# A change to a kernel

A Trainium2 kernel in raw Bass for eight cores. Each change is traced through the code before it is run; then its result is given, and at the end why.

## The inputs

The reference program's inputs, by name, type and shape, before any split over the cores:

~~~text
x: float32 [4, 512, 512]
ctx_1024: float32 [4, 512, 256]
L0_xattn_in_proj_w: float32 [512, 256]
L0_xattn_conv_w: float32 [512, 4]
L0_xattn_conv_b: float32 [512]
L0_xattn_x_proj_w: float32 [48, 512]
L0_xattn_dt_proj_w: float32 [512, 16]
L0_xattn_dt_proj_b: float32 [512]
L0_xattn_A_log: float32 [512, 16]
L0_xattn_D: float32 [512]
L0_ffn_lut: float32 [16]
L0_ffn_gate_idx: int32 [1376, 512]
L0_ffn_up_idx: int32 [1376, 512]
L0_ffn_down_idx: int32 [512, 1376]
~~~

## The kernel

This version passes the check below. Parts that the changes do not touch are left out, as marked.

~~~python
from contextlib import ExitStack
import concourse.bass as bass
import concourse.mybir as mybir
ALU = mybir.AluOpType
ACT = mybir.ActivationFunctionType
AX = mybir.AxisListType
F32 = mybir.dt.float32
F16 = mybir.dt.float16
I32 = mybir.dt.int32
I16 = mybir.dt.int16
P = 128
EPS = 1e-5
INTER = 1376
CORES = 8
def mamba_ffn(nc, ctx_t, x_gate, x_own, win_t, conv_w, conv_b, xproj_t, dt_t, dt_b, a_log, d_skip, lut_rep, shape_c,
              idx_gu, idx_dn, out):
    DM, L = ctx_t.shape
    DI = win_t.shape[1]
    DS = a_log.shape[1]
    DR = dt_t.shape[0]
    KC = conv_w.shape[1]
    NX = xproj_t.shape[1]
    TO, HID = x_own.shape
    ET, KM, TT, ST = DI // P, DM // P, TO // P, HID // P
    OWN = L - TO
    NLUT = 16
    NPAIR = NLUT // 2
    HALF = P // 2
    KG = HID // HALF
    JT = -(-INTER // P)
    NH = 2 * JT
    JD = 5
    NS = NH + JD
    TREE = JT - JD
    GRP = 2
    NGRP = DS // GRP
    DEC_RING = 3
    FAR, EVEN = 2, 6
    HSLOTS = 4
    YSLOTS = 3
    RING = 4
    ACT_LINES = (5, 3, 1, 6, 2, 4, 0)
    LINES = len(ACT_LINES)
    PLANES = NLUT // 2
    def rows(j):
        return min(P, INTER - j * P)
    def width(s):
        return KG * rows(s // 2) if s < NH else 2 * HID
    def gu_col(s):
        return sum(width(t) for t in range(s))
    def units(s):
        return [(c, min(512, width(s) - c)) for c in range(0, width(s), 512)]
    def unit_no(s):
        return sum(len(units(t)) for t in range(s))
    b_d = nc.dram_tensor("b_scratch", [DS, L], F32, kind="Internal").ap()
    ctx = ExitStack()
    with ctx:
        def sem(name):
            return ctx.enter_context(nc.semaphore(name))
        def sb(name, shape, dt=F32, stack=ctx):
            return stack.enter_context(nc.sbuf_tensor(name, shape, dt))
        bank = [ctx.enter_context(nc.psum_tensor(f"bank{i}", [P, 512], F32)) for i in range(8)]
# ... lines 63 to 66 left out
        x1 = sb("x1", [P, TT, HID])
        gz = sb("gz", [P, TT, DI])
        acc_d = sb("acc_d", [P, TT, DI])
        z_t = sb("z_t", [P, TT, DI])
        ct = sb("ct", [P, TT, DS])
# ... lines 72 to 76 left out
        ident, stripe = consts[:, 0:P], consts[:, P:2 * P]
# ... lines 78 to 81 left out
        lut_d = sb("lut_d", [P, NPAIR])
        lut_hi16 = sb("lut_hi16", [P, NPAIR], F16)
        lut_hi = sb("lut_hi", [P, NPAIR])
        lut_lo = sb("lut_lo", [P, NPAIR])
        table = sb("table", [P, PLANES, P], F16)
        lut_i = sb("lut_i", [P, 2], I32)
        sc = sb("sc", [P, 8])
        out_scale, tanh_scale = sc[:, 0:1], sc[:, 1:2]
        half = sb("half", [P, ST])
        neg_ident = sb("neg_ident", [P, P], F16)
        stats = sb("stats", [P, ST, 6])
        mv = sb("mv", [P, ST, 2])
        zsc = sb("zsc", [P, 4, ST])
        stats2 = sb("stats2", [P, TT, 6])
        mv2 = sb("mv2", [P, TT, 2])
        nsc = sb("nsc", [P, 4, TT])
        zn = x1[:].rearrange("p a (b t) -> p (a b) t", t=TO)
        z_tanh = z_t[:].rearrange("p a (b t) -> p (a b) t", t=TO)
        with ExitStack() as before:
            ctx_sb = sb("ctx_sb", [P, KM, L], stack=before)
            win_sb = sb("win_sb", [P, KM, DI], stack=before)
            xpad = sb("xpad", [P, ET, L + KC - 1], stack=before)
            conv_diag = sb("conv_diag", [P, 2, KC, P], stack=before)
            warm = sb("warm", [P, 512], F16, stack=before)
            d_diag = sb("d_diag", [P, ET, P], stack=before)
# ... lines 107 to 120 left out
        wd_hi, wd_lo = wd[:, :, 0, :], wd[:, :, 1, :]
# ... lines 122 to 129 left out
        xn = sb("xn", [P, TT, KG, 2, HALF])
        xt_hi = sb("xt_hi", [P, KG, TO], F16)
        xt_lo = sb("xt_lo", [P, KG, TO], F16)
        g_tanh = sb("g_tanh", [P, RING, TO])
        q_gate = sb("q_gate", [P, RING, TO])
        h_hi = sb("h_hi", [P, JT, TO], F16)
        sb("under_planes", [P, PLANES * KG * P - TT * HID * 2 - KG * TO - 2 * RING * TO - JT * TO // 2])
        out_sb = sb("out_sb", [P, TT, HID])
        h_lo = sb("h_lo", [P, JT, TO], F16)
        names = """warm_ready ctx_loaded win_loaded cw_loaded vec_loaded consts_loaded lut_loaded xg_loaded proj_loaded
            x_loaded
            idxd_loaded half_ready pad_zero setup_act diag_ready lut_step table_ready xp_ready xpad_ready v_ready
            vh_ready u_ready xdbl_ready xdbl_copied dt_ready abs_ready relu_ready exp_ready w_ready t_ready ln_ready
            lnt_ready delta_ready du_ready ctt_ready ct_ready ud_ready ud_copied zstat zpow zn_ready ztanh_ready
            gz_ready gzt_ready gz_copied b_stored idx_cast planes_ready unit_ready unit_copied db_done dec_done scan_done
            ht_ready yp_ready y_even y_odd merged accd_done x1_ready fin_stat npow xn_ready xnt_ready xhi_ready
            xsub_ready xlo_ready negi_ready
            bit0_ready masks_ready pairs_act line_seven picked level wdhi_ready wdlo_ready gu_ready tanh_ready q_ready
            hs_ready hhi_ready hlo_ready dn_ready out_ready out_stored""".split()
        S = {name: sem(name) for name in names}
        idx_loaded = [sem(f"idx_loaded{i}") for i in range(2)]
        conv_step = [sem(f"conv_step{i}") for i in range(2)]
        b_loaded = [sem(f"b_loaded{i}") for i in range(2)]
        block = ctx.enter_context(nc.Block())
        DEC_BANK = (0, 1, 2)
        CONV_BANK = (7, 3, 4, 5)
        CONV_PE = 2
        XP_ORDER = (2, 3, 0, 1)
        U_ORDER = (0, 2, 3, 1)
        WARM = 14
        GU_BANK = (7, 0, 1, 2)
        OUT_BANK = (3, 4)
        TURN_BANK = (3, 4)
        DECAY_BANK = (5, 6, 7)
        IN_SCAN = 2
        SCAN_STEPS = [min(NS, IN_SCAN + (n * (NS - IN_SCAN)) // (DS - 1)) for n in range(DS + 1)]
        assert SCAN_STEPS[DS] == NS
        GATES = ((), (0,), (1, 2), (3, 4), (5, 6), (7, 8), (9,), (10,))
        assert TREE == 6 and [j for g in GATES for j in g] == list(range(JT))
        def idx_count(s):
            return sum(16 if t < NH else 32 for t in range(s % 2, s + 1, 2))
        def decay_bank(n, et):
            return bank[DECAY_BANK[(n * ET + et) % DEC_RING]]
        @block.sync
        def _(sp):
            def load_idx(s):
                if s >= 2:
                    sp.wait_ge(S["idx_cast"], s - 1)
                if s < NH:
                    w = width(s)
                    sp.dma_start(idx_in[:, s % 2, 0:w], idx_gu[:, gu_col(s):gu_col(s) + w])\
                        .then_inc(idx_loaded[s % 2], 16)
                else:
                    j = s - NH
                    for side in range(2):
                        sp.dma_start(idx_in[side * HALF:(side + 1) * HALF, s % 2, :].rearrange("p (a h) -> p a h", a=2),
                                     idx_dn[:, j * HID:(j + 1) * HID].rearrange("(a p) h -> p a h", a=2))\
                            .then_inc(idx_loaded[s % 2], 16)
            sp.dma_start(ctx_sb[:], ctx_t.rearrange("(k p) l -> p k l", p=P)).then_inc(S["ctx_loaded"], 16)
            sp.dma_start(win_sb[:], win_t.rearrange("(k p) e -> p k e", p=P)).then_inc(S["win_loaded"], 16)
            sp.dma_start(xg_sb[:], x_gate.rearrange("(s p) h -> p s h", p=P)).then_inc(S["xg_loaded"], 16)
            sp.dma_start(xproj_sb[:], xproj_t.rearrange("(t p) k -> p t k", p=P)).then_inc(S["proj_loaded"], 16)
            sp.dma_start(dt_sb[:], dt_t).then_inc(S["proj_loaded"], 16)
            load_idx(0)
            load_idx(1)
            load_idx(2)
            load_idx(3)
            sp.wait_ge(S["xdbl_copied"], 1)
            sp.dma_start(b_d, xdbl[DR:DR + DS, :]).then_inc(S["b_stored"], 16)
            sp.wait_ge(S["b_stored"], 16)
            sp.wait_ge(S["u_ready"], ET)
            sp.wait_ge(S["zn_ready"], ST)
            sp.wait_ge(S["ctt_ready"], 1)
            for g in range(NGRP):
                if g >= 2:
                    for s in range(SCAN_STEPS[(g - 2) * GRP], SCAN_STEPS[(g - 1) * GRP]):
                        if s + 2 < NS:
                            load_idx(s + 2)
                    sp.wait_ge(S["db_done"], (g - 1) * GRP)
                sp.dma_start(b_rows[:, g % 2], b_d[g * GRP:(g + 1) * GRP, :].partition_broadcast(P))\
                    .then_inc(b_loaded[g % 2], 16)
            for s in range(SCAN_STEPS[DS - 2 * GRP], NS - 2):
                load_idx(s + 2)
            sp.wait_ge(S["idx_cast"], NS)
            sp.dma_start(out_sb[:], x_own.rearrange("(c p) h -> p c h", p=P)).then_inc(S["x_loaded"], 16)
            for tt in range(TT):
                sp.wait_ge(S["out_ready"], tt + 1)
                sp.dma_start(out[tt * P:(tt + 1) * P, :], out_sb[:, tt, :]).then_inc(S["out_stored"], 16)
            sp.wait_ge(S["out_stored"], TT * 16)
        @block.gpsimd
        def _(pool):
            pool.memset(half[:], -0.5).then_inc(S["half_ready"], 1)
            for et in range(ET):
                pool.memset(xpad[:, et, 0:KC - 1], 0.0).then_inc(S["pad_zero"], 1)
            pool.wait_ge(S["consts_loaded"], 16)
            pool.tensor_scalar(neg_ident[:], ident, -1.0, 1.0, ALU.mult, ALU.mult).then_inc(S["negi_ready"], 1)
            pool.wait_ge(S["zstat"], ST + 3)
            pool.wait_ge(S["half_ready"], 1)
            pool.tensor_tensor(zsc[:, 2, :], zsc[:, 0, :], half[:], ALU.pow).then_inc(S["zpow"], 1)
            pool.wait_ge(S["zpow"], 1)
            pool.tensor_scalar(zsc[:, 3, :], zsc[:, 2, :], 0.5, 1.0, ALU.mult, ALU.mult).then_inc(S["zpow"], 1)
            pool.wait_ge(S["zpow"], 2)
            for st in range(ST):
                pool.tensor_scalar(zn[:, st, :], xg_sb[:, st, 0:TO], zsc[:, 1, st:st + 1], zsc[:, 3, st:st + 1],
                                   ALU.add, ALU.mult).then_inc(S["zn_ready"], 1)
            pool.dma_start(idx_d[:], idx_dn[:, JD * HID:].rearrange("p (j h) -> p j h", j=TREE)).then_inc(S["idxd_loaded"], 16)
            def state(n):
                g = n // GRP
                if n == 1:
                    pool.wait_ge(S["db_done"], 1)
                else:
                    pool.wait_ge(S["planes_ready"], PLANES * SCAN_STEPS[n - 1])
                if n % GRP == 0:
                    pool.wait_ge(b_loaded[g % 2], 16 * (g // 2 + 1))
                if n >= HSLOTS:
                    pool.wait_ge(S["ht_ready"], (n - HSLOTS + 1) * TT)
                pool.tensor_tensor(h[:, n % HSLOTS], du[:],
                                   b_rows[:, g % 2, n % GRP:n % GRP + 1, :].to_broadcast([P, ET, L]),
                                   ALU.mult).then_inc(S["db_done"], 1)
            def add(n):
                pool.wait_ge(S["yp_ready"], (n + 1) * TT)
                if n == 0:
                    pool.wait_ge(S["ud_copied"], TT)
                if n % 2 == 0:
                    if n >= 2:
                        pool.wait_ge(S["y_even"], 16 * (n // 2))
                    pool.dma_start(acc_d[:], y_part[:, n % YSLOTS], accum_op=ALU.add).then_inc(S["y_even"], 16)
                else:
                    if n >= 5:
                        pool.wait_ge(S["y_odd"], 16 * ((n - 3) // 2))
                    pool.dma_start(z_t[:], y_part[:, n % YSLOTS], accum_op=ALU.add).then_inc(S["y_odd"], 16)
            def merge():
                pool.wait_ge(S["yp_ready"], (DS - 1) * TT)
                pool.wait_ge(S["planes_ready"], PLANES * NS)
                pool.wait_ge(S["y_odd"], 16 * (DS // 2 - 2))
                pool.tensor_tensor(z_t[:], z_t[:], y_part[:, (DS - 2) % YSLOTS], ALU.add).then_inc(S["merged"], 1)
                pool.wait_ge(S["merged"], 1)
                pool.wait_ge(S["y_even"], 16 * (DS // 2 - 1))
                pool.tensor_tensor(acc_d[:], acc_d[:], z_t[:], ALU.add).then_inc(S["merged"], 1)
            for n in range(1, DS):
                if n == DS - 1:
                    add(n - 2)
                state(n)
                if 2 <= n < DS - 1 and n != 3:
                    add(n - 2)
            merge()
            pool.wait_ge(S["fin_stat"], 4)
            pool.tensor_tensor(nsc[:, 2, :], nsc[:, 0, :], half[:, 0:TT], ALU.pow).then_inc(S["npow"], 1)
            pool.wait_ge(S["npow"], 1)
            pool.tensor_scalar(nsc[:, 3, :], nsc[:, 2, :], 256.0, 1.0, ALU.mult, ALU.mult).then_inc(S["npow"], 1)
        @block.scalar
        def _(act):
            act.dma_start(cw[:], conv_w.rearrange("(t p) k -> p t k", p=P)).then_inc(S["cw_loaded"], 16)
            act.dma_start(consts[:], shape_c).then_inc(S["consts_loaded"], 16)
            act.dma_start(lut_in[:], lut_rep).then_inc(S["lut_loaded"], 16)
            with nc.allow_non_contiguous_dma(reason="512 numbers each"):
                for i, v in enumerate((conv_b, dt_b, d_skip)):
                    act.dma_start(vec[:, i, :], v.rearrange("(t p) -> p t", p=P)).then_inc(S["vec_loaded"], 16)
            act.dma_start(neg_a[:], a_log.rearrange("(t p) n -> p t n", p=P)).then_inc(S["vec_loaded"], 16)
            def copy_units(s):
                for i, (c, w) in enumerate(units(s)):
                    k = unit_no(s) + i
                    act.wait_ge(S["unit_ready"], k + 1)
                    if s < NH:
                        act.copy(w_gu[:, gu_col(s) + c:gu_col(s) + c + w], bank[DEC_BANK[k % 3]][:, 0:w])\
                            .then_inc(S["unit_copied"], 1)
                    else:
                        r = slice(i * HALF, (i + 1) * HALF)
                        act.copy(wd_hi[r, s - NH, :], bank[DEC_BANK[k % 3]][0:HALF, :])
                        act.copy(wd_lo[r, s - NH, :], bank[DEC_BANK[k % 3]][HALF:P, :]).then_inc(S["unit_copied"], 1)
            def cast(s):
                act.wait_ge(idx_loaded[s % 2], idx_count(s))
                if s >= 2:
                    act.wait_ge(S["planes_ready"], (s - 1) * PLANES)
                w = width(s)
                act.activation(idx_s[:, s % 2, 0:w], idx_in[:, s % 2, 0:w], ACT.Identity, bias=below)\
                    .then_inc(S["idx_cast"], 1)
            def decay(r):
                n, et = r // ET, r % ET
                if r >= DEC_RING:
                    act.wait_ge(S["scan_done"], r - DEC_RING + 1)
                if n == 0:
                    act.wait_ge(S["delta_ready"], et + 1)
                act.activation(decay_bank(n, et)[:], delta[:, et, :], ACT.Exp,
                               scale=neg_a[:, et, n:n + 1]).then_inc(S["dec_done"], 1)
            def weigh(n):
                m = n - YSLOTS
                if n == 0:
                    act.wait_ge(S["ct_ready"], 1)
                if n == 1:
                    act.wait_ge(S["gz_ready"], 1)
                    part = z_t
                else:
# ... lines 323 to 395 left out
            def lines(j):
                act.wait_ge(S["bit0_ready"], j + 1)
                if j < 2:
                    act.wait_ge(S["ht_ready"], (DS - 2 + 2 * j) * TT)
                for k in ACT_LINES:
                    if j >= 2 and k == 6:
# ... lines 402 to 408 left out
            def high_down(j):
                act.wait_ge(S["level"], j + 1)
                if j == 0:
                    act.wait_ge(S["scan_done"], DS * ET)
                    act.wait_ge(S["merged"], 2)
                act.copy(wd_hi[:, JD + j, :], pair[:, j % 2, 0, :]).then_inc(S["wdhi_ready"], 1)
            def gate(j):
                r = rows(j)
                act.wait_ge(S["gu_ready"], j + 1)
                if j >= RING:
                    act.wait_ge(S["q_ready"], j - RING + 1)
                act.activation(g_tanh[0:r, j % RING, :], bank[GU_BANK[j % 4]][0:r, 0:TO], ACT.Tanh,
                               scale=tanh_scale[0:r, :]).then_inc(S["tanh_ready"], 1)
            def high_h(j):
                r = rows(j)
                act.wait_ge(S["hs_ready"], j + 1)
                act.copy(h_hi[0:r, j, :], q_gate[0:r, j % RING, :]).then_inc(S["hhi_ready"], 1)
            lines(0)
            lines(1)
            for g in range(KG // 2):
                act.wait_ge(S["xnt_ready"], g + 1)
                act.copy(xt_hi[:, 2 * g:2 * g + 2, :], bank[3 + g][:].rearrange("p (a t) -> p a t", t=TO))\
                    .then_inc(S["xhi_ready"], 1)
            for g in range(KG // 2):
                act.wait_ge(S["xsub_ready"], g + 1)
                act.copy(xt_lo[:, 2 * g:2 * g + 2, :], bank[3 + g][:].rearrange("p (a t) -> p a t", t=TO))\
                    .then_inc(S["xlo_ready"], 1)
            for j in range(TREE):
                for i in GATES[j]:
                    gate(i)
                high_down(j)
                if j:
                    for i in GATES[j - 1]:
                        high_h(i)
                if j + 2 < TREE:
                    lines(j + 2)
# ... lines 445 to 451 left out
        def _(dve):
# ... lines 453 to 461 left out
            dve.tensor_reduce(sc[:, 2:3], lut_in[:, NLUT // 2:], AX.X, ALU.max, apply_absolute_value=True)\
                .then_inc(step, 1)
            dve.wait_ge(step, 1)
            dve.tensor_scalar(sc[:, 3:4], sc[:, 2:3], 1e-12, None, ALU.max).then_inc(step, 1)
            dve.wait_ge(step, 2)
            dve.tensor_scalar(lut_i[:, 0:1], sc[:, 3:4].bitcast(I32), 0x7F800000, None, ALU.bitwise_and)\
                .then_inc(step, 1)
            dve.wait_ge(step, 3)
            dve.tensor_scalar(lut_i[:, 1:2], lut_i[:, 0:1], -1.0, float(0x7F000000), ALU.mult, ALU.add)\
                .then_inc(step, 1)
            dve.wait_ge(step, 4)
            dve.tensor_scalar(lut_s[:], lut_in[:], lut_i[:, 1:2].bitcast(F32), 2.0 ** 10, ALU.mult, ALU.mult)\
                .then_inc(step, 1)
            dve.tensor_scalar(tanh_scale, lut_i[:, 0:1].bitcast(F32), 2.0 ** -19, None, ALU.mult).then_inc(step, 1)
            dve.tensor_scalar(sc[:, 4:5], lut_i[:, 0:1].bitcast(F32), lut_i[:, 0:1].bitcast(F32), None, ALU.mult)\
                .then_inc(step, 1)
            dve.wait_ge(step, 7)
            dve.tensor_scalar(out_scale, sc[:, 4:5], lut_i[:, 0:1].bitcast(F32), 2.0 ** -5, ALU.mult, ALU.mult)\
                .then_inc(step, 1)
            twos = lut_all.rearrange("p (j two) -> p j two", two=2)
            dve.tensor_tensor(lut_d[:], twos[:, :, 1], twos[:, :, 0], ALU.subtract).then_inc(step, 1)
# ... lines 483 to 493 left out
            def planes(s):
                w = width(s)
                dve.wait_ge(S["idx_cast"], s + 1)
                if s >= 2:
                    dve.wait_ge(S["unit_ready"], unit_no(s - 1))
                for q in range(PLANES):
                    dve.tensor_scalar(plane[:, s % 2, q, 0:w], idx_s[:, s % 2, 0:w], float(q), None,
                                      ALU.is_equal).then_inc(S["planes_ready"], 1)
# ... lines 502 to 522 left out
            for st in range(ST):
                dve.bn_stats(stats[:, st, :], xg_sb[:, st, :]).then_inc(S["zstat"], 1)
            dve.wait_ge(S["zstat"], ST)
            for st in range(ST):
                m = dve.bn_aggr(mv[:, st, :], stats[:, st, :])
            m.then_inc(S["zstat"], 1)
            dve.wait_ge(S["zstat"], ST + 1)
            dve.tensor_scalar(zsc[:, 0, :], mv[:, :, 1], EPS, None, ALU.add).then_inc(S["zstat"], 1)
            dve.tensor_scalar(zsc[:, 1, :], mv[:, :, 0], -1.0, None, ALU.mult).then_inc(S["zstat"], 1)
            planes(1)
            for et in range(ET):
                dve.wait_ge(S["exp_ready"], et + 1)
                dve.tensor_scalar(du[:, et, :], v_half[:, et, :], 1.0, None, ALU.add).then_inc(S["w_ready"], 1)
                dve.wait_ge(S["w_ready"], et + 1)
                dve.scalar_tensor_tensor(v_half[:, et, :], du[:, et, :], 1.0, v_half[:, et, :],
                                         ALU.subtract, ALU.subtract).then_inc(S["t_ready"], 1)
            for et in range(ET):
                dve.wait_ge(S["t_ready"], et + 1)
# ... lines 541 to 556 left out
            dve.wait_ge(b_loaded[0], 16)
            dve.tensor_tensor(h[:, 0], du[:], b_rows[:, 0, 0:1, :].to_broadcast([P, ET, L]), ALU.mult)\
                .then_inc(S["db_done"], 1)
            def scans(n):
                dve.wait_ge(S["db_done"], n + 1)
                for et in range(ET):
                    dve.wait_ge(S["dec_done"], n * ET + et + 1)
                    dve.tensor_tensor_scan(h[:, n % HSLOTS, et, :], decay_bank(n, et)[:],
                                           h[:, n % HSLOTS, et, :], 0.0, ALU.mult, ALU.add).then_inc(S["scan_done"], 1)
            def last_output(n):
                dve.wait_ge(S["merged"], 2)
                dve.wait_ge(S["ct_ready"], 1)
                for tt in range(TT):
                    dve.wait_ge(S["ht_ready"], n * TT + tt + 1)
                    dve.scalar_tensor_tensor(acc_d[:, tt, :], bank[TURN_BANK[tt]][:], ct[:, tt, n:n + 1],
                                             acc_d[:, tt, :], ALU.mult, ALU.add).then_inc(S["accd_done"], 1)
            dve.wait_ge(S["ztanh_ready"], 1)
            dve.scalar_tensor_tensor(zn, z_tanh, 1.0, zn, ALU.add, ALU.mult).then_inc(S["gz_ready"], 1)
            for n in range(DS):
                scans(n)
                for s in range(SCAN_STEPS[n], SCAN_STEPS[n + 1]):
                    planes(s)
            def lowest_bit(j):
                if j == 0:
                    dve.wait_ge(S["idxd_loaded"], 16)
                    dve.wait_ge(S["db_done"], DS)
                if j >= 2:
                    dve.wait_ge(S["pairs_act"], (j - 1) * LINES)
                dve.tensor_scalar(bit0[:, j % 2, :], idx_d[:, j, :], 1, None, ALU.bitwise_and)\
                    .then_inc(S["bit0_ready"], 1)
            def line_seven(j):
                dve.wait_ge(S["bit0_ready"], j + 1)
                if j < 2:
                    dve.wait_ge(S["ht_ready"], (DS - 2 + 2 * j) * TT)
                else:
                    dve.wait_ge(S["picked"], 2 * (j - 2) + 1)
                dve.tensor_scalar(pair[:, j % 2, NPAIR - 1, :], bit0[:, j % 2, :], lut_d[:, NPAIR - 1:NPAIR],
                                  lut_all[:, NLUT - 2:NLUT - 1], ALU.mult, ALU.add).then_inc(S["line_seven"], 1)
            def low_down(j):
                dve.wait_ge(S["wdhi_ready"], j + 1)
                dve.tensor_tensor(wd_lo[:, JD + j, :], pair[:, j % 2, 0, :], wd_hi[:, JD + j, :], ALU.subtract)\
                    .then_inc(S["wdlo_ready"], 1)
            def mask(j, i):
                if j >= 1:
                    if i < 2:
                        dve.wait_ge(S["picked"], 2 * (j - 1) + i + 1)
                    else:
                        dve.wait_ge(S["level"], j)
                dve.tensor_scalar(bits[:, i, :], idx_d[:, j, :], 2 << i, None, ALU.bitwise_and)\
                    .then_inc(S["masks_ready"], 1)
            def select(j):
                dve.wait_ge(S["pairs_act"], (j + 1) * LINES)
                dve.wait_ge(S["line_seven"], j + 1)
                for i, inc in ((0, S["picked"]), (1, S["picked"]), (2, S["level"])):
                    k = NPAIR >> (i + 1)
                    dst = pair[:, j % 2].rearrange("p (k two r) w -> p k two r w", two=2, r=1 << i)
                    dve.wait_ge(S["masks_ready"], 3 * j + i + 1)
                    if i:
                        dve.wait_ge(S["picked"], 2 * j + i)
                    dve.copy_predicated(dst[:, :, 0, 0, :], bits[:, i:i + 1, :].to_broadcast([P, k, HID]),
                                        dst[:, :, 1, 0, :]).then_inc(inc, 1)
                    if i == 0 and j + 2 < TREE:
                        lowest_bit(j + 2)
                        line_seven(j + 2)
                    if i and j + 1 < TREE:
                        mask(j + 1, i - 1)
            def gate(j):
                r = rows(j)
                dve.wait_ge(S["tanh_ready"], j + 1)
                if j >= RING:
                    dve.wait_ge(S["hlo_ready"], j - RING + 1)
                dve.scalar_tensor_tensor(q_gate[0:r, j % RING, :], g_tanh[0:r, j % RING, :], 1.0,
                                         bank[GU_BANK[j % 4]][0:r, 0:TO], ALU.add, ALU.mult).then_inc(S["q_ready"], 1)
                dve.wait_ge(S["q_ready"], j + 1)
                dve.scalar_tensor_tensor(q_gate[0:r, j % RING, :], bank[GU_BANK[j % 4]][0:r, TO:2 * TO], 2.0 ** -42,
                                         q_gate[0:r, j % RING, :], ALU.mult, ALU.mult).then_inc(S["hs_ready"], 1)
            def low_h(j):
                r = rows(j)
                dve.wait_ge(S["hhi_ready"], j + 1)
                dve.tensor_tensor(h_lo[0:r, j, :], q_gate[0:r, j % RING, :], h_hi[0:r, j, :], ALU.subtract)\
                    .then_inc(S["hlo_ready"], 1)
            lowest_bit(0)
            line_seven(0)
            last_output(DS - 1)
            lowest_bit(1)
            line_seven(1)
            dve.wait_ge(S["accd_done"], TT)
            dve.wait_ge(S["gzt_ready"], TT)
            dve.wait_ge(S["gz_copied"], TT)
            for tt in range(TT):
                dve.tensor_tensor(x1[:, tt], acc_d[:, tt], gz[:, tt], ALU.mult).then_inc(S["x1_ready"], 1)
            dve.wait_ge(S["x_loaded"], 16)
            for tt in range(TT):
                dve.wait_ge(S["x1_ready"], TT + tt)
                dve.tensor_tensor(x1[:, tt], x1[:, tt], out_sb[:, tt], ALU.add).then_inc(S["x1_ready"], 1)
                if tt == 0:
                    for i in range(3):
                        mask(0, i)
                dve.wait_ge(S["x1_ready"], TT + tt + 1)
                m = dve.bn_stats(stats2[:, tt, :], x1[:, tt, :])
            m.then_inc(S["fin_stat"], 1)
            dve.wait_ge(S["fin_stat"], 1)
            for tt in range(TT):
                m = dve.bn_aggr(mv2[:, tt, :], stats2[:, tt, :])
            m.then_inc(S["fin_stat"], 1)
            dve.wait_ge(S["fin_stat"], 2)
            dve.tensor_scalar(nsc[:, 0, :], mv2[:, :, 1], EPS, None, ALU.add).then_inc(S["fin_stat"], 1)
            dve.tensor_scalar(nsc[:, 1, :], mv2[:, :, 0], -1.0, None, ALU.mult).then_inc(S["fin_stat"], 1)
            dve.wait_ge(S["npow"], 2)
            dve.wait_ge(S["unit_ready"], unit_no(NS))
            for tt in range(TT):
                dve.tensor_scalar(xn[:, tt], x1[:, tt].rearrange("p (g w) -> p g w", w=HALF).unsqueeze(2)
                                  .broadcast_to([P, KG, 2, HALF]), nsc[:, 1, tt:tt + 1], nsc[:, 3, tt:tt + 1],
                                  ALU.add, ALU.mult).then_inc(S["xn_ready"], 1)
            select(0)
            mask(1, 2)
            low_down(0)
            for j in range(1, TREE):
                select(j)
                for i in GATES[j]:
                    gate(i)
                if j + 1 < TREE:
                    mask(j + 1, 2)
                low_down(j)
                for i in GATES[j - 1]:
                    low_h(i)
            for j in range(TREE, TREE + 2):
                for i in GATES[j]:
                    gate(i)
                for i in GATES[j - 1]:
                    low_h(i)
            low_h(JT - 1)
            for tt in range(TT):
                dve.wait_ge(S["dn_ready"], tt + 1)
                dve.scalar_tensor_tensor(out_sb[:, tt, :], bank[OUT_BANK[tt]][:], out_scale, x1[:, tt, :],
                                         ALU.mult, ALU.add).then_inc(S["out_ready"], 1)
        @block.tensor
        def _(pe):
            def decode(s):
                for i, (c, w) in enumerate(units(s)):
                    k = unit_no(s) + i
                    if k >= 3:
                        pe.wait_ge(S["unit_copied"], k - 2)
                    for q in range(PLANES):
                        if i == 0:
                            pe.wait_ge(S["planes_ready"], s * PLANES + q + 1)
                        if s == 0 and i == 0:
                            pe.wait_ge(S["table_ready"], 2 * q + 2)
                        m = pe.matmul(bank[DEC_BANK[k % 3]][:, 0:w], table[:, q, :], plane[:, s % 2, q, c:c + w],
                                      start=(q == 0), stop=(q == PLANES - 1))
                    m.then_inc(S["unit_ready"], 1)
            pe.wait_ge(S["warm_ready"], 1)
            for _ in range(WARM):
# ... lines 710 to 733 left out
            for et in range(ET):
                if et < CONV_PE:
                    pe.wait_ge(S["vh_ready"], 2 * U_ORDER.index(et) + 2)
                pe.matmul(bank[CONV_BANK[et]][:], dt_sb[:, et * P:(et + 1) * P], xdbl[0:DR, :],
                          start=True, stop=True).then_inc(S["dt_ready"], 1)
            for tt in range(TT):
                m = pe.transpose(bank[6][:, tt * NX:(tt + 1) * NX], xdbl[:, OWN + tt * P:OWN + (tt + 1) * P],
# ... lines 741 to 751 left out
            def turn_gate(tt):
                pe.wait_ge(S["gz_ready"], 1)
                pe.wait_ge(S["ud_copied"], tt + 1)
                for st in range(ST):
                    m = pe.transpose(bank[TURN_BANK[tt]][:, st * P:(st + 1) * P], zn[:, st, tt * P:(tt + 1) * P], ident)
                m.then_inc(S["gzt_ready"], 1)
            def turn(n):
                for tt in range(TT):
                    if n == 0:
                        pe.wait_ge(S["gz_copied"], tt + 1)
                    else:
                        pe.wait_ge(S["yp_ready"], (n - 1) * TT + tt + 1)
                    for et in range(ET):
                        if tt == 0:
                            pe.wait_ge(S["scan_done"], n * ET + et + 1)
                        m = pe.transpose(bank[TURN_BANK[tt]][:, et * P:(et + 1) * P],
                                         h[:, n % HSLOTS, et, OWN + tt * P:OWN + (tt + 1) * P], ident)
                    m.then_inc(S["ht_ready"], 1)
            for tt in range(TT):
                turn_gate(tt)
            for n in range(DS):
                turn(n)
                for s in range(SCAN_STEPS[n], SCAN_STEPS[n + 1]):
                    decode(s)
            pe.wait_ge(S["accd_done"], TT)
            pe.wait_ge(S["xn_ready"], TT)
            for g in range(KG // 2):
                for i in range(2 * TT):
                    a, tt = i // TT, i % TT
                    m = pe.matmul(bank[3 + g][:, i * P:(i + 1) * P],
                                  xn[:, tt, 2 * g + a].rearrange("p two w -> p (two w)"), ident, is_transpose=True,
                                  start=(i == 0), stop=(i == 2 * TT - 1))
                m.then_inc(S["xnt_ready"], 1)
            pe.wait_ge(S["negi_ready"], 1)
            for g in range(KG // 2):
                pe.wait_ge(S["xhi_ready"], g + 1)
                pe.matmul(bank[3 + g][:], neg_ident[:], xt_hi[:, 2 * g:2 * g + 2, :].rearrange("p a t -> p (a t)"),
                          start=False, stop=True, skip_group_check=True).then_inc(S["xsub_ready"], 1)
            def gate_up(j):
                r = rows(j)
                if j == 0:
                    pe.wait_ge(S["unit_copied"], unit_no(NS))
                if j >= 4:
                    pe.wait_ge(S["hs_ready"], j - 3)
                for part in range(2):
                    c0 = gu_col(2 * j + part)
                    for g in range(KG):
                        if j == 0 and part == 0:
                            pe.wait_ge(S["xlo_ready"], g // 2 + 1)
                        for i, v in enumerate((xt_hi, xt_lo)):
                            m = pe.matmul(bank[GU_BANK[j % 4]][0:r, part * TO:(part + 1) * TO],
                                          w_gu[:, c0 + g * r:c0 + (g + 1) * r], v[:, g, :],
                                          start=(g == 0 and i == 0), stop=(g == KG - 1 and i == 1))
                m.then_inc(S["gu_ready"], 1)
            def down(j):
                r = rows(j)
                pe.wait_ge(S["hlo_ready"], j + 1)
                if j >= JD:
                    pe.wait_ge(S["wdlo_ready"], j - JD + 1)
                if j == 0:
                    pe.wait_ge(S["xlo_ready"], KG // 2)
                for tt in range(TT):
                    toks = slice(tt * P, (tt + 1) * P)
                    for i, (v, w) in enumerate(((h_hi, wd_hi), (h_lo, wd_hi), (h_hi, wd_lo))):
                        m = pe.matmul(bank[OUT_BANK[tt]][:], v[0:r, j, toks], w[0:r, j, :],
                                      start=(j == 0 and i == 0), stop=(j == JT - 1 and i == 2))
                    if j == JT - 1:
                        m.then_inc(S["dn_ready"], 1)
            for j in range(JT):
                gate_up(j)
                if j >= 4:
                    down(j - 4)
            for j in range(JT - 4, JT):
                down(j)
def build(nc, shapes):
    args = [nc.dram_tensor(f"in_{k}", shape, dt, kind="ExternalInput").ap() for k, shape, dt in shapes]
    out = nc.dram_tensor("out_0", [256, 512], F32, kind="ExternalOutput").ap()
    mamba_ffn(nc, *args, out)
def kernel(x, ctx_1024, L0_xattn_in_proj_w, L0_xattn_conv_w, L0_xattn_conv_b, L0_xattn_x_proj_w,
           L0_xattn_dt_proj_w, L0_xattn_dt_proj_b, L0_xattn_A_log, L0_xattn_D, L0_ffn_lut,
           L0_ffn_gate_idx, L0_ffn_up_idx, L0_ffn_down_idx):
    import numpy as np
    import concourse.bacc as bacc
    from concourse.bass_utils import run_bass_kernel_spmd
    part, half = 128, 64
    def lay(a):
        return np.ascontiguousarray(np.asarray(a))
# ... lines 839 to 841 left out
    gate, up, down = lay(L0_ffn_gate_idx), lay(L0_ffn_up_idx), lay(L0_ffn_down_idx)
# ... lines 843 to 856 left out
    lut_rep = lay(np.concatenate([np.concatenate([np.tile(lut[:nl], (half, 1)), np.tile(lut[nl:], (half, 1))], axis=0),
                                  np.tile(lut, (part, 1))], axis=1))
# ... lines 859 to 876 left out
        cols = np.concatenate([np.arange(h * own, (h + 1) * own), np.arange((1 - h) * own, (2 - h) * own)])
# ... lines 878 to 891 left out
~~~

## The check

Each version is built for the chip and then run in the instruction-level simulator with its race detector on. The run must end, and the outputs must be finite and agree with the reference within bounds. A version can fail by a data race, a semaphore race, a deadlock, NaN or inf, wrong values, a read of memory that it has not written, or a refusal by the build. The simulator fills memory that was never written with NaN and refuses most reads of bytes that still belong to an earlier tile. The race detector takes semaphore waits and drains, with what follows from them, as order. Queue order serves between TensorE's matmuls and transposes, except in the row-tile case below; on another engine it does not order a compute instruction's write after an earlier compute instruction's read, whatever the distance. It also counts as data races, when nothing orders them, two engines on one PSUM bank and 32-partition quadrant, reads included; two matmuls from different row tiles of one tiling mode into one bank and quadrant; and two Pool instructions in which different Q7 cores both read or both write the same 16 partitions, the cores being counted from each operand's start partition. A wait on an engine's compute instruction covers its earlier compute instructions. Most reads of SBUF or PSUM bytes last written under another tensor's name are refused, padding included.

## Change 1, to the kernel above

~~~diff
--- before.py
+++ after.py
@@ -88,13 +88,12 @@
         sc = sb("sc", [P, 8])
         out_scale, tanh_scale = sc[:, 0:1], sc[:, 1:2]
         half = sb("half", [P, ST])
-        neg_ident = sb("neg_ident", [P, P], F16)
         stats = sb("stats", [P, ST, 6])
         mv = sb("mv", [P, ST, 2])
         zsc = sb("zsc", [P, 4, ST])
         stats2 = sb("stats2", [P, TT, 6])
         mv2 = sb("mv2", [P, TT, 2])
-        nsc = sb("nsc", [P, 4, TT])
+        nsc = sb("nsc", [P, 3, TT])
         zn = x1[:].rearrange("p a (b t) -> p (a b) t", t=TO)
         z_tanh = z_t[:].rearrange("p a (b t) -> p (a b) t", t=TO)
         with ExitStack() as before:
@@ -142,8 +141,8 @@
             vh_ready u_ready xdbl_ready xdbl_copied dt_ready abs_ready relu_ready exp_ready w_ready t_ready ln_ready
             lnt_ready delta_ready du_ready ctt_ready ct_ready ud_ready ud_copied zstat zpow zn_ready ztanh_ready
             gz_ready gzt_ready gz_copied b_stored idx_cast planes_ready unit_ready unit_copied db_done dec_done scan_done
-            ht_ready yp_ready y_even y_odd merged accd_done x1_ready fin_stat npow xn_ready xnt_ready xhi_ready
-            xsub_ready xlo_ready negi_ready
+            ht_ready yp_ready y_even y_odd merged accd_done x1_ready fin_stat xn_ready xnt_ready xhi_ready
+            xlo_ready
             bit0_ready masks_ready pairs_act line_seven picked level wdhi_ready wdlo_ready gu_ready tanh_ready q_ready
             hs_ready hhi_ready hlo_ready dn_ready out_ready out_stored""".split()
         S = {name: sem(name) for name in names}
@@ -212,17 +211,19 @@
                 load_idx(s + 2)
             sp.wait_ge(S["idx_cast"], NS)
             sp.dma_start(out_sb[:], x_own.rearrange("(c p) h -> p c h", p=P)).then_inc(S["x_loaded"], 16)
-            for tt in range(TT):
-                sp.wait_ge(S["out_ready"], tt + 1)
-                sp.dma_start(out[tt * P:(tt + 1) * P, :], out_sb[:, tt, :]).then_inc(S["out_stored"], 16)
-            sp.wait_ge(S["out_stored"], TT * 16)
+            sp.wait_ge(S["out_ready"], 2)
+            sp.dma_start(out[0:P, :], out_sb[:, 0, :]).then_inc(S["out_stored"], 16)
+            for c in range(2):
+                cols = slice(c * (HID // 2), (c + 1) * (HID // 2))
+                sp.wait_ge(S["out_ready"], 3 + c)
+                sp.dma_start(out[P:TO, cols], out_sb[:, 1, cols]).then_inc(S["out_stored"], 16)
+            sp.wait_ge(S["out_stored"], 3 * 16)
         @block.gpsimd
         def _(pool):
             pool.memset(half[:], -0.5).then_inc(S["half_ready"], 1)
             for et in range(ET):
                 pool.memset(xpad[:, et, 0:KC - 1], 0.0).then_inc(S["pad_zero"], 1)
             pool.wait_ge(S["consts_loaded"], 16)
-            pool.tensor_scalar(neg_ident[:], ident, -1.0, 1.0, ALU.mult, ALU.mult).then_inc(S["negi_ready"], 1)
             pool.wait_ge(S["zstat"], ST + 3)
             pool.wait_ge(S["half_ready"], 1)
             pool.tensor_tensor(zsc[:, 2, :], zsc[:, 0, :], half[:], ALU.pow).then_inc(S["zpow"], 1)
@@ -273,10 +274,6 @@
                 if 2 <= n < DS - 1 and n != 3:
                     add(n - 2)
             merge()
-            pool.wait_ge(S["fin_stat"], 4)
-            pool.tensor_tensor(nsc[:, 2, :], nsc[:, 0, :], half[:, 0:TT], ALU.pow).then_inc(S["npow"], 1)
-            pool.wait_ge(S["npow"], 1)
-            pool.tensor_scalar(nsc[:, 3, :], nsc[:, 2, :], 256.0, 1.0, ALU.mult, ALU.mult).then_inc(S["npow"], 1)
         @block.scalar
         def _(act):
             act.dma_start(cw[:], conv_w.rearrange("(t p) k -> p t k", p=P)).then_inc(S["cw_loaded"], 16)
@@ -429,10 +426,6 @@
                 act.wait_ge(S["xnt_ready"], g + 1)
                 act.copy(xt_hi[:, 2 * g:2 * g + 2, :], bank[3 + g][:].rearrange("p (a t) -> p a t", t=TO))\
                     .then_inc(S["xhi_ready"], 1)
-            for g in range(KG // 2):
-                act.wait_ge(S["xsub_ready"], g + 1)
-                act.copy(xt_lo[:, 2 * g:2 * g + 2, :], bank[3 + g][:].rearrange("p (a t) -> p a t", t=TO))\
-                    .then_inc(S["xlo_ready"], 1)
             for j in range(TREE):
                 for i in GATES[j]:
                     gate(i)
@@ -563,15 +556,6 @@
                     dve.wait_ge(S["dec_done"], n * ET + et + 1)
                     dve.tensor_tensor_scan(h[:, n % HSLOTS, et, :], decay_bank(n, et)[:],
                                            h[:, n % HSLOTS, et, :], 0.0, ALU.mult, ALU.add).then_inc(S["scan_done"], 1)
-            def last_output(n):
-                dve.wait_ge(S["merged"], 2)
-                dve.wait_ge(S["ct_ready"], 1)
-                for tt in range(TT):
-                    dve.wait_ge(S["ht_ready"], n * TT + tt + 1)
-                    dve.scalar_tensor_tensor(acc_d[:, tt, :], bank[TURN_BANK[tt]][:], ct[:, tt, n:n + 1],
-                                             acc_d[:, tt, :], ALU.mult, ALU.add).then_inc(S["accd_done"], 1)
-            dve.wait_ge(S["ztanh_ready"], 1)
-            dve.scalar_tensor_tensor(zn, z_tanh, 1.0, zn, ALU.add, ALU.mult).then_inc(S["gz_ready"], 1)
             for n in range(DS):
                 scans(n)
                 for s in range(SCAN_STEPS[n], SCAN_STEPS[n + 1]):
@@ -637,37 +621,44 @@
                     .then_inc(S["hlo_ready"], 1)
             lowest_bit(0)
             line_seven(0)
-            last_output(DS - 1)
             lowest_bit(1)
-            line_seven(1)
-            dve.wait_ge(S["accd_done"], TT)
-            dve.wait_ge(S["gzt_ready"], TT)
+            for i in range(3):
+                mask(0, i)
+            dve.wait_ge(S["merged"], 2)
+            dve.wait_ge(S["ct_ready"], 1)
             dve.wait_ge(S["gz_copied"], TT)
-            for tt in range(TT):
-                dve.tensor_tensor(x1[:, tt], acc_d[:, tt], gz[:, tt], ALU.mult).then_inc(S["x1_ready"], 1)
             dve.wait_ge(S["x_loaded"], 16)
             for tt in range(TT):
-                dve.wait_ge(S["x1_ready"], TT + tt)
-                dve.tensor_tensor(x1[:, tt], x1[:, tt], out_sb[:, tt], ALU.add).then_inc(S["x1_ready"], 1)
-                if tt == 0:
-                    for i in range(3):
-                        mask(0, i)
-                dve.wait_ge(S["x1_ready"], TT + tt + 1)
-                m = dve.bn_stats(stats2[:, tt, :], x1[:, tt, :])
-            m.then_inc(S["fin_stat"], 1)
-            dve.wait_ge(S["fin_stat"], 1)
-            for tt in range(TT):
-                m = dve.bn_aggr(mv2[:, tt, :], stats2[:, tt, :])
-            m.then_inc(S["fin_stat"], 1)
-            dve.wait_ge(S["fin_stat"], 2)
-            dve.tensor_scalar(nsc[:, 0, :], mv2[:, :, 1], EPS, None, ALU.add).then_inc(S["fin_stat"], 1)
-            dve.tensor_scalar(nsc[:, 1, :], mv2[:, :, 0], -1.0, None, ALU.mult).then_inc(S["fin_stat"], 1)
-            dve.wait_ge(S["npow"], 2)
-            dve.wait_ge(S["unit_ready"], unit_no(NS))
-            for tt in range(TT):
+                step = 7 * tt
+                dve.wait_ge(S["ht_ready"], (DS - 1) * TT + tt + 1)
+                dve.scalar_tensor_tensor(acc_d[:, tt, :], bank[TURN_BANK[tt]][:], ct[:, tt, DS - 1:DS],
+                                         acc_d[:, tt, :], ALU.mult, ALU.add).then_inc(S["accd_done"], 1)
+                dve.wait_ge(S["accd_done"], tt + 1)
+                dve.tensor_tensor(x1[:, tt], acc_d[:, tt], gz[:, tt], ALU.mult).then_inc(S["fin_stat"], 1)
+                dve.wait_ge(S["fin_stat"], step + 1)
+                dve.tensor_tensor(x1[:, tt], x1[:, tt], out_sb[:, tt], ALU.add).then_inc(S["fin_stat"], 1)
+                dve.wait_ge(S["fin_stat"], step + 2)
+                dve.bn_stats(stats2[:, tt, :], x1[:, tt, :]).then_inc(S["fin_stat"], 1)
+                dve.wait_ge(S["fin_stat"], step + 3)
+                dve.bn_aggr(mv2[:, tt, :], stats2[:, tt, :]).then_inc(S["fin_stat"], 1)
+                dve.wait_ge(S["fin_stat"], step + 4)
+                dve.tensor_scalar(nsc[:, 0, tt:tt + 1], mv2[:, tt, 1:2], EPS, 2.0 ** -16, ALU.add, ALU.mult)\
+                    .then_inc(S["fin_stat"], 1)
+                dve.tensor_scalar(nsc[:, 1, tt:tt + 1], mv2[:, tt, 0:1], -1.0, None, ALU.mult)\
+                    .then_inc(S["fin_stat"], 1)
+                dve.wait_ge(S["fin_stat"], step + 6)
+                dve.tensor_tensor(nsc[:, 2, tt:tt + 1], nsc[:, 0, tt:tt + 1], half[:, tt:tt + 1], ALU.mult)\
+                    .then_inc(S["fin_stat"], 1)
+                dve.wait_ge(S["fin_stat"], step + 7)
+                dve.wait_ge(S["unit_ready"], unit_no(NS))
                 dve.tensor_scalar(xn[:, tt], x1[:, tt].rearrange("p (g w) -> p g w", w=HALF).unsqueeze(2)
-                                  .broadcast_to([P, KG, 2, HALF]), nsc[:, 1, tt:tt + 1], nsc[:, 3, tt:tt + 1],
+                                  .broadcast_to([P, KG, 2, HALF]), nsc[:, 1, tt:tt + 1], nsc[:, 2, tt:tt + 1],
                                   ALU.add, ALU.mult).then_inc(S["xn_ready"], 1)
+            line_seven(1)
+            for g in range(KG // 2):
+                dve.wait_ge(S["xhi_ready"], g + 1)
+                dve.tensor_tensor(xt_lo[:, 2 * g:2 * g + 2, :], bank[3 + g][:].rearrange("p (a t) -> p a t", t=TO),
+                                  xt_hi[:, 2 * g:2 * g + 2, :], ALU.subtract).then_inc(S["xlo_ready"], 1)
             select(0)
             mask(1, 2)
             low_down(0)
@@ -686,9 +677,10 @@
                 for i in GATES[j - 1]:
                     low_h(i)
             low_h(JT - 1)
-            for tt in range(TT):
+            for c in range(2 * TT):
+                tt, cols = c // 2, slice((c % 2) * (HID // 2), (c % 2 + 1) * (HID // 2))
                 dve.wait_ge(S["dn_ready"], tt + 1)
-                dve.scalar_tensor_tensor(out_sb[:, tt, :], bank[OUT_BANK[tt]][:], out_scale, x1[:, tt, :],
+                dve.scalar_tensor_tensor(out_sb[:, tt, cols], bank[OUT_BANK[tt]][:, cols], out_scale, x1[:, tt, cols],
                                          ALU.mult, ALU.add).then_inc(S["out_ready"], 1)
         @block.tensor
         def _(pe):
@@ -774,19 +766,15 @@
                 for s in range(SCAN_STEPS[n], SCAN_STEPS[n + 1]):
                     decode(s)
             pe.wait_ge(S["accd_done"], TT)
-            pe.wait_ge(S["xn_ready"], TT)
-            for g in range(KG // 2):
-                for i in range(2 * TT):
-                    a, tt = i // TT, i % TT
-                    m = pe.matmul(bank[3 + g][:, i * P:(i + 1) * P],
-                                  xn[:, tt, 2 * g + a].rearrange("p two w -> p (two w)"), ident, is_transpose=True,
-                                  start=(i == 0), stop=(i == 2 * TT - 1))
-                m.then_inc(S["xnt_ready"], 1)
-            pe.wait_ge(S["negi_ready"], 1)
-            for g in range(KG // 2):
-                pe.wait_ge(S["xhi_ready"], g + 1)
-                pe.matmul(bank[3 + g][:], neg_ident[:], xt_hi[:, 2 * g:2 * g + 2, :].rearrange("p a t -> p (a t)"),
-                          start=False, stop=True, skip_group_check=True).then_inc(S["xsub_ready"], 1)
+            for tt in range(TT):
+                pe.wait_ge(S["xn_ready"], tt + 1)
+                for g in range(KG // 2):
+                    for a in range(2):
+                        m = pe.matmul(bank[3 + g][:, (a * TT + tt) * P:(a * TT + tt + 1) * P],
+                                      xn[:, tt, 2 * g + a].rearrange("p two w -> p (two w)"), ident, is_transpose=True,
+                                      start=(tt == 0 and a == 0), stop=(tt == TT - 1 and a == 1))
+                    if tt == TT - 1:
+                        m.then_inc(S["xnt_ready"], 1)
             def gate_up(j):
                 r = rows(j)
                 if j == 0:
@@ -803,26 +791,31 @@
                                           w_gu[:, c0 + g * r:c0 + (g + 1) * r], v[:, g, :],
                                           start=(g == 0 and i == 0), stop=(g == KG - 1 and i == 1))
                 m.then_inc(S["gu_ready"], 1)
-            def down(j):
+            def down(j, tt):
                 r = rows(j)
+                toks = slice(tt * P, (tt + 1) * P)
+                for i, (v, w) in enumerate(((h_hi, wd_hi), (h_lo, wd_hi), (h_hi, wd_lo))):
+                    m = pe.matmul(bank[OUT_BANK[tt]][:], v[0:r, j, toks], w[0:r, j, :],
+                                  start=(j == 0 and i == 0), stop=(j == JT - 1 and i == 2))
+                if j == JT - 1:
+                    m.then_inc(S["dn_ready"], 1)
+            def down_waits(j):
                 pe.wait_ge(S["hlo_ready"], j + 1)
                 if j >= JD:
                     pe.wait_ge(S["wdlo_ready"], j - JD + 1)
                 if j == 0:
                     pe.wait_ge(S["xlo_ready"], KG // 2)
-                for tt in range(TT):
-                    toks = slice(tt * P, (tt + 1) * P)
-                    for i, (v, w) in enumerate(((h_hi, wd_hi), (h_lo, wd_hi), (h_hi, wd_lo))):
-                        m = pe.matmul(bank[OUT_BANK[tt]][:], v[0:r, j, toks], w[0:r, j, :],
-                                      start=(j == 0 and i == 0), stop=(j == JT - 1 and i == 2))
-                    if j == JT - 1:
-                        m.then_inc(S["dn_ready"], 1)
             for j in range(JT):
                 gate_up(j)
                 if j >= 4:
-                    down(j - 4)
-            for j in range(JT - 4, JT):
-                down(j)
+                    down_waits(j - 4)
+                    for tt in range(TT):
+                        down(j - 4, tt)
+            for tt in range(TT):
+                for j in range(JT - 4, JT):
+                    if tt == 0:
+                        down_waits(j)
+                    down(j, tt)
 def build(nc, shapes):
     args = [nc.dram_tensor(f"in_{k}", shape, dt, kind="ExternalInput").ap() for k, shape, dt in shapes]
     out = nc.dram_tensor("out_0", [256, 512], F32, kind="ExternalOutput").ap()
~~~

### Trace

1. The diff, hunk by hunk:
   - Buffers: `neg_ident` is removed, and `nsc` shrinks from `[P, 4, TT]` to `[P, 3, TT]`.
   - Semaphores: `npow`, `xsub_ready` and `negi_ready` leave the names; `gz_ready`, `gzt_ready` and `x1_ready` stay.
   - SP: three output DMAs instead of two; `out_ready` is waited at 2, 3 and 4, `out_stored` at 48.
   - Pool: the `neg_ident` write and the final pow and scale pair are removed.
   - Scalar: the `xt_lo` copies are removed.
   - Vector, before the scan loop: `last_output` is removed, and so are the `ztanh_ready` wait and the `scalar_tensor_tensor` on `zn` that increments `gz_ready`.
   - Vector, final part: it runs per `tt` on `fin_stat` with step 7; `nsc[:, 2]` comes from an `ALU.mult`; `line_seven(1)` moves; `xt_lo` is written by a subtract from banks 3 and 4.
   - Vector, output: four half-row pieces.
   - Tensor: the transposes are ordered by `tt`, the subtracting matmuls are removed, and `down` is split by `tt`.

2. Output stores. The Vector loop has c = 0, 1, 2, 3, giving (tt, cols) = (0, 0:256), (0, 256:512), (1, 0:256), (1, 256:512). SP waits for 2 before it stores rows 0:128, for 3 before the first half of the rest, and for 4 before the second. The three DMAs add 3 * 16 = 48, which is the last wait. Each piece is stored after its write, and this closes.

3. Removed names. The printed uses of `negi_ready`, `xsub_ready` and `npow` all go in the diff: the Pool producers and wait, the Scalar wait, the Vector wait, and the Tensor wait and producer. `ztanh_ready` stays in the list, but its printed Vector wait is gone. Is anything still waiting on an increment that went away?

4. The removed line was `dve.scalar_tensor_tensor(zn, z_tanh, 1.0, zn, ALU.add, ALU.mult).then_inc(S["gz_ready"], 1)`. It did two things: it multiplied `zn` by tanh + 1, and it raised `gz_ready`. No added line on any engine names `gz_ready`. The printed waits remain:
   - Tensor, `turn_gate(tt)`: `pe.wait_ge(S["gz_ready"], 1)`.
   - Scalar, `weigh(1)`: `act.wait_ge(S["gz_ready"], 1)`, before `part = z_t`.

5. Could a hidden line raise it? The end of `weigh`, part of the Scalar block and part of the Vector set-up are left out. The printed multiply is what makes `zn` the gate that `turn_gate` transposes, and the wait needs only 1. A second increment elsewhere would let that wait pass before the multiply. The printed lines give this semaphore one producer, the removed instruction, so its value stays 0.

6. Following Tensor. `for tt in range(TT): turn_gate(tt)` comes before `for n in range(DS): turn(n)`. At tt = 0 the first instruction is the wait for `gz_ready` >= 1, and with the value at 0 it never passes. So no `gzt_ready`, no `ht_ready` from `turn(0)`, and no `decode` from the scan loop is issued.

7. Following Vector. `scans(0)` needs `db_done` >= 1 and `dec_done` >= 1 to 4, which do not depend on the gate. `scans(1)` to `scans(3)` need Pool states 1 to 3 and their decays. Pool's `state(4)` waits for `ht_ready` >= (4 - 4 + 1) * 2 = 2, and `ht_ready` remains 0. Before that, `add(0)`, called after `state(2)`, waits for `yp_ready` >= 2. The printed `turn` waits on `yp_ready` before it overwrites the bank of the previous turned state, so `yp_ready` likely follows turned states, which never appear. Pool stops there, in `add(0)`, after `db_done` has reached 3, and Vector stops by `scans(3)` at the latest, waiting for `db_done` >= 4. The chain has no exit on any schedule.

8. Arithmetic of the new normalisation. The old Pool code computed (var + EPS) to the power -0.5, then times 256. The new code scales first: (var + EPS) * 2^-16, whose power -0.5 would be 256 / sqrt(var + EPS). The added line reads `dve.tensor_tensor(nsc[:, 2, tt:tt + 1], nsc[:, 0, tt:tt + 1], half[:, tt:tt + 1], ALU.mult)`. With var near 1 it gives 2^-16 * -0.5 = -7.6e-6 where 256 is needed. `xn` would be almost zero and of the wrong sign, a finite wrong value. It lies behind the hang.

9. Final chain counts. tt = 0: product 1, sum 2, `bn_stats` 3, `bn_aggr` 4, two scalars 5 and 6, `nsc[:, 2]` 7. tt = 1 starts at step = 7 and ends at 14. Each wait equals the count of what came before it, so the chain is ordered. `half` is a Pool memset, which Pool completes before its `zpow` work and long before `merged` reaches 2; Vector waits for `merged` >= 2.

10. Banks 3 and 4. Does a tt = 0 transpose start while Vector reads a bank? Tensor first waits for `accd_done` >= TT = 2, so both `TURN_BANK` reads are done. The increment for tt = 1 comes after `xn_ready` reaches 1, and Tensor then starts with both present. For each g, the start at tt = 0, a = 0 clears the bank's bits once; the later transposes go to their own columns, (a * 2 + tt) * 128 = 0, 256, 128, 384, and each transpose overwrites its columns. `xnt_ready` is raised only at tt = 1.

11. `xt_lo`. Vector waits for `xhi_ready` >= g + 1, which follows both the transposes and the Scalar read of that bank. The subtract takes one PSUM input and one SBUF input, which the Trainium skill's PSUM page allows (at most one tensor input from PSUM). `gate_up` waits for `xlo_ready` >= 1 or 2, and `down_waits(0)` for 2, before OUT_BANK (3, 4) is overwritten. This closes.

12. `down` split. The last four j run for tt = 0 first, with `down_waits(j)` inside that pass; tt = 1 reuses the same operands. Each bank still receives j = 0 to 10 in order, with the start at j = 0 and the stop at j = 10, and `dn_ready` reaches 2. This is sound.

13. Weighing. The missing `gz_ready` increment is met first and on every schedule: Tensor halts at the head of `turn_gate(0)`, then Pool, Vector and Scalar halt behind it. The `ALU.mult` in place of a power would give wrong values, but it is reached only after the scan. The remaining risk in the forecast is an unseen producer of `gz_ready`, and in that case the values would still be wrong. The expected outcome is a deadlock.

Verdict before the run: it deadlocks (chance of passing: 2 in 100).

### Result

The version deadlocked.

~~~text
DeadlockException: Deadlock detected!
simulate(): machine quiescent with 14 timeline(s) still parked — deadlock:
  Core 0: PE is stuck at I-1822 (EventSemaphore, just before kernel.py:748): gz_ready (Sem142) is 0 and must be >= 1. Nothing found on this core adds to it.
  Core 0: ACT is stuck at I-360 (TensorCopy, kernel.py:383): gzt_ready (Sem143) is 0 and must be >= 1. PE I-1826 (Matmult, kernel.py:748) would add 1, but comes 4 instructions after I-1822, where PE is stuck; 1 more instruction would add to it.
  Core 0: SP is stuck at I-76 (DMACopy, kern
~~~

## Trying a fix

Steps 4 to 6 found it: PE is stuck on gz_ready (Sem142), 0 for 1; ACT's gzt_ready follows, and the message is cut at SP. The gate multiply must return. Step 8's ALU.mult needs a power; Pool's form is the only printed one, so Pool supplies it per tt.

~~~diff
--- before.py
+++ after.py
@@ -142,5 +142,5 @@
             lnt_ready delta_ready du_ready ctt_ready ct_ready ud_ready ud_copied zstat zpow zn_ready ztanh_ready
             gz_ready gzt_ready gz_copied b_stored idx_cast planes_ready unit_ready unit_copied db_done dec_done scan_done
-            ht_ready yp_ready y_even y_odd merged accd_done x1_ready fin_stat xn_ready xnt_ready xhi_ready
+            ht_ready yp_ready y_even y_odd merged accd_done x1_ready fin_stat npow xn_ready xnt_ready xhi_ready
             xlo_ready
             bit0_ready masks_ready pairs_act line_seven picked level wdhi_ready wdlo_ready gu_ready tanh_ready q_ready
@@ -275,4 +275,8 @@
                     add(n - 2)
             merge()
+            for tt in range(TT):
+                pool.wait_ge(S["fin_stat"], 6 * (tt + 1))
+                pool.tensor_tensor(nsc[:, 2, tt:tt + 1], nsc[:, 0, tt:tt + 1], half[:, tt:tt + 1], ALU.pow)\
+                    .then_inc(S["npow"], 1)
         @block.scalar
         def _(act):
@@ -557,4 +561,6 @@
                     dve.tensor_tensor_scan(h[:, n % HSLOTS, et, :], decay_bank(n, et)[:],
                                            h[:, n % HSLOTS, et, :], 0.0, ALU.mult, ALU.add).then_inc(S["scan_done"], 1)
+            dve.wait_ge(S["ztanh_ready"], 1)
+            dve.scalar_tensor_tensor(zn, z_tanh, 1.0, zn, ALU.add, ALU.mult).then_inc(S["gz_ready"], 1)
             for n in range(DS):
                 scans(n)
@@ -630,5 +636,5 @@
             dve.wait_ge(S["x_loaded"], 16)
             for tt in range(TT):
-                step = 7 * tt
+                step = 6 * tt
                 dve.wait_ge(S["ht_ready"], (DS - 1) * TT + tt + 1)
                 dve.scalar_tensor_tensor(acc_d[:, tt, :], bank[TURN_BANK[tt]][:], ct[:, tt, DS - 1:DS],
@@ -647,8 +653,5 @@
                 dve.tensor_scalar(nsc[:, 1, tt:tt + 1], mv2[:, tt, 0:1], -1.0, None, ALU.mult)\
                     .then_inc(S["fin_stat"], 1)
-                dve.wait_ge(S["fin_stat"], step + 6)
-                dve.tensor_tensor(nsc[:, 2, tt:tt + 1], nsc[:, 0, tt:tt + 1], half[:, tt:tt + 1], ALU.mult)\
-                    .then_inc(S["fin_stat"], 1)
-                dve.wait_ge(S["fin_stat"], step + 7)
+                dve.wait_ge(S["npow"], tt + 1)
                 dve.wait_ge(S["unit_ready"], unit_no(NS))
                 dve.tensor_scalar(xn[:, tt], x1[:, tt].rearrange("p (g w) -> p g w", w=HALF).unsqueeze(2)
~~~

The restored multiply raises gz_ready to 1 before the scans, so turn_gate can start. Each tt now adds 6 to fin_stat; Pool waits for 6 and 12, and Vector for npow 1 and 2, which also covers nsc[:, 1]. The power of (var + EPS) * 2^-16 is 256 / sqrt(var + EPS). The main risk is the earlier mask(0, i), whose buffer bits is declared in left-out lines and may share bytes with something still in use. Chance of passing: 84 in 100.

The patched version passed the check.

The run confirms the patch: it ends with values inside the bounds, in the simulator only, not on a chip. The restored pair cures the hang and the gate data. The power on Pool corrects step 8's scale, though no run tested that hunk alone; it gives up the change's Vector-only normalisation, with a hop to Pool for each `tt`. The early `mask(0, i)` calls, a doubt over left-out lines, raised nothing.

## Why change 1 failed

A wait whose count has no remaining increment passes on no schedule. That rule is in the code and in the message. Before the change, the multiply in front of the scan loop gave both the count and the data, and its `ztanh_ready` wait ordered the read of `z_tanh`.

The hidden second fault is one of arithmetic: a factor of -0.5 is not a power of -0.5. Before the change, Pool's `ALU.pow` and its times 256 supplied the scale.

A chip would hang too: the Trainium skill's page on debugging hangs names an unsatisfiable semaphore wait as a cause. Not run there.

The trace in hindsight. Steps 4 and 6 decided it: the removed producer and the PE wait that the message names. The result settles step 5's doubt about left-out lines, since nothing on the core adds to `gz_ready`.

Step 7's conclusion holds: `add(0)` follows `state(2)`, so while `yp_ready` is short of 2, `db_done` can reach 3 at most and `scans(3)` cannot start. Its exact stopping point for Pool rests partly on left-out lines for `yp_ready`, the decays and the index casts, and it omits that `state(2)` first waits for `planes_ready`; the printed part of the message does not show where Pool stopped.

Step 10's columns hold as well: "0, 256, 128, 384" are in issue order, with (tt, a) = (0,0), (0,1), (1,0), (1,1).

Steps 1, 10 and 11 miscount the banks and the waits. `HID` is 512, so `KG` is 8 and `KG // 2` is 4: the transposes write `bank[3 + g]` for g = 0 to 3, and the subtract reads the same banks 3 to 6, not 3 and 4 alone. Banks 5 and 6 are decay banks, and Vector's last scan read of them comes before the `accd_done` increments that Tensor waits for. In step 11, `gate_up` waits for `xlo_ready` from 1 to 4 and `down_waits(0)` for 4, not 2. The order that both steps conclude still holds.

Step 8's wrong scale, -7.6e-6 for variance near 1, was never reached by a run. The patched version replaces it with a power, and the pass fits the step's figure of 256 / sqrt(var + EPS). Step 9's count of 7 for each `tt` becomes 6 there, with `npow` carrying the seventh.

To carry over. When a cleanup deletes an instruction that carries a `then_inc`, search every engine for waits on that semaphore and for readers of the data it wrote, even when the name stays in the list.
